# A change to a kernel

A Trainium2 kernel in raw Bass. Each change is traced through the code before it is run; then its result is given, and at the end why.

## The inputs

The reference program's inputs, by name, type and shape:

~~~text
x: float32 [2500, 256]
src: int32 [80000]
dst: int32 [80000]
L0_gnn_W_l: float32 [256, 256]
L0_gnn_W_r: float32 [256, 256]
L0_gnn_b_r: float32 [256]
L0_mix_Wq: float32 [256, 256]
L0_mix_bq: float32 [256]
L0_mix_Wk: float32 [256, 256]
L0_mix_bk: float32 [256]
L0_mix_Wv: float32 [256, 256]
L0_mix_bv: float32 [256]
L0_mix_Wo: float32 [256, 256]
L0_mix_bo: float32 [256]
L0_mix_W1: float32 [256, 1024]
L0_mix_b1: float32 [1024]
L0_mix_W2: float32 [1024, 256]
L0_mix_b2: float32 [256]
L0_mix_ln1_g: float32 [256]
L0_mix_ln1_b: float32 [256]
L0_mix_ln2_g: float32 [256]
L0_mix_ln2_b: float32 [256]
L0_ffn_attention_mask: float32 [8, 1, 1, 512]
L0_ffn_wr: float32 [256, 1]
L0_ffn_br: float32 [1]
L0_ffn_w1: float32 [256, 1024]
L0_ffn_b1: float32 [1024]
L0_ffn_w2: float32 [1024, 256]
L0_ffn_b2: float32 [256]
~~~

## The kernel

This version passes the check below. Parts that the changes do not touch are left out, as marked.

~~~python
import concourse.bass as bass
from concourse import mybir
from contextlib import ExitStack
P = 128
N = 2500
D = 256
DK = D // P
H = 1024
HK = H // P
HEADS = 8
DH = D // HEADS
HPC = P // DH
E = 80000
NT = -(-N // P)
LAST = N - (NT - 1) * P
ET = E // P
W = 16
WPB = P // W
NW = NT * WPB
HW_ = NW // 2
TPW = 6
KEYS = W * NT
EP = 125
EK = ET // EP
EPS = 1e-5
LO = 2.0 ** 11
KEEP = int(0.5 * N) - 1
ROWS = ["bk", "bv", "bo", "g1", "c1", "b2", "g2", "c2", "bg", "wr", "fb2"]
CW = P + HPC
class Tile:
    def __init__(self, n, j=None):
        self.n, self.j, self.par = n, j, n % 2
        self.i = n if j is None else j * 2 + n
        self.half = n // 2 if j is None else j + n // 2
    def back(self, k):
        return Tile(self.n - k, self.j)
    def real(self):
        return self.j is not None or 0 <= self.n < NT
    def done(self, per=1):
        if self.j is None:
            return per * max(0, min(self.n + 1, NT))
        return self.i * per + per
def steps(eng, total, body):
    for n in range(3):
        body(Tile(n))
    with eng.Fori(0, 8) as j:
        body(Tile(3, j))
        body(Tile(4, j))
    for n in range(19, total):
        body(Tile(n))
def wait(eng, sem, value):
    if not isinstance(value, int) or value > 0:
        eng.wait_ge(sem, value)
def wait_apart(eng, sem, value, met):
    if not isinstance(value, int):
        value = eng.snap(eng.to_reg(value))
    eng.wait_ge(*met)
    eng.wait_ge(sem, value)
class Chain:
    def __init__(self, eng, sem, per, tile=0):
        self.eng, self.sem, self.per, self.base, self.n = eng, sem, per, tile * per, 0
# ... lines 62 to 69 left out
def gps_layer(nc, x, src, dst, w_l, w_r, w_q, w_k, w_v, w_o, w_1, w_2, f_1, f_2, rows, cols, out,
              xq_d, xg_d, w_d):
    f32, f16, i32 = mybir.dt.float32, mybir.dt.float16, mybir.dt.int32
    ALU, ACT = mybir.AluOpType, mybir.ActivationFunctionType
    V, G, A, T = nc.vector, nc.gpsimd, nc.scalar, nc.tensor
    NR = len(ROWS)
    ctx = ExitStack()
    with ctx:
        def sb(name, shape, dt=f32):
            return ctx.enter_context(nc.sbuf_tensor(name, shape, dt))
        def over(held, at, shape, dt=f32):
            size, n = {f32: 4, i32: 4, f16: 2}[dt], 1
            for k in shape[1:]:
                n *= k
            end = at + -(-n * size // 4)
            v = held[0:shape[0], at:end].bitcast(dt)[:, 0:n] if dt != f32 else held[0:shape[0], at:end]
            if len(shape) == 3:
                v = v.rearrange("p (a b) -> p a b", a=shape[1])
            if len(shape) == 4:
                v = v.rearrange("p (a b c) -> p a b c", a=shape[1], b=shape[2])
            return v, end
        def sem(name):
            return ctx.enter_context(nc.semaphore(name))
# ... lines 93 to 96 left out
        yw_m = sb("yw", [P, NT * D])
# ... lines 98 to 105 left out
        rowt = sb("rowt", [P, NR * D + 1])
        colt = sb("colt", [P, DK + 2 * HK])
        ident = sb("ident", [P, P])
        same_head = sb("same_head", [P, P])
        head_of = sb("head_of", [P, HPC])
        before = sb("before", [P, P])
        iota_s = sb("iota_s", [P, P], f16)
        iota_k = sb("iota_k", [P, KEYS], f16)
        one16 = sb("one16", [P, 1], f16)
        ones = sb("ones", [P, P])
        scale_lo = sb("scale_lo", [P, 1])
        minus_half = sb("minus_half", [P, NT])
        win0 = sb("win0", [EP, NW])
        key0 = sb("key0", [HW_, 2])
        joff = sb("joff", [HW_, 2, TPW])
        row = {n: rowt[:, i * D:(i + 1) * D] for i, n in enumerate(ROWS)}
        br = rowt[:, NR * D:NR * D + 1]
        bq, b1c, fb1c = colt[:, 0:DK], colt[:, DK:DK + HK], colt[:, DK + HK:DK + 2 * HK]
        adj_m = sb("adj", [P, NT * P])
        adj = adj_m[:, :].bitcast(f16).rearrange("p (u c d) -> p u c d", u=2, c=NT)
        dlast, at = over(adj_m, 0, [EP, EK, P], i32)
        e_d, at = over(adj_m, at, [HW_, 2, TPW * P], i32)
        e_a, at = over(yw_m, 0, [HW_, 2, TPW * P], i32)
        e_b, at = over(yw_m, at, [HW_, 2, TPW * P], i32)
        e_c, at = over(yw_m, at, [HW_, 2, TPW * P], i32)
        dlastf = sb("dlastf", [EP, EK])
        passed = sb("passed", [EP, EK, NW], f16)
        first = sb("first", [HW_, 2])
        gidx = sb("gidx", [HW_, 2, TPW], i32)
        cov = sb("cov", [HW_, 1])
        covered = sb("covered", [P, 1])
        covered_m1 = sb("covered_m1", [P, 1])
        flag = sb("flag", [P, 1], i32)
        scol = sb("scol", [P, NW * TPW])
        kcol = sb("kcol", [P, NW * TPW])
        blk = sb("blk", [P, 2, 2, WPB * TPW])
        oh_m = sb("oh", [P, TPW * (P + KEYS)])
        oh_s, at = over(oh_m, 0, [P, 2, TPW * P], f16)
        oh_k, at = over(oh_m, at, [P, 2, TPW * KEYS], f16)
        oh_s = oh_s.rearrange("p u (j n) -> p u j n", j=TPW)
        oh_k = oh_k.rearrange("p u (j n) -> p u j n", j=TPW)
        sidx = sb("sidx", [P, 1], i32)
        didx = sb("didx", [P, 1], i32)
        dcol = sb("dcol", [P, 1])
        msg = sb("msg", [P, 2 * D], f16)
        stats = sb("stats", [P, NT, 6])
        mv = sb("mv", [P, NT, 2])
# ... lines 153 to 155 left out
        xs, at = over(hid_m, 0, [P, 2, D])
        lo32, at = over(hid_m, at, [P, D])
        xq, at = over(hid_m, at, [P, 2, 2, D])
        kb, at = over(oh_m, 0, [P, D])
        kmin, at = over(oh_m, at, [P, D])
        kexp, at = over(oh_m, at, [P, D])
        qb, at = over(oh_m, at, [P, D])
        qmin, at = over(oh_m, at, [P, D])
        qexp, at = over(oh_m, at, [P, D])
        kphi, at = over(oh_m, at, [P, 2, D])
        vv, at = over(oh_m, at, [P, 2, DK, P + 1])
        io_m = sb("io", [P, 6 * D])
        wkv, at = over(io_m, 0, [P, DK, 2 * D])
        wq, at = over(io_m, at, [P, DK, D])
        ksum = sb("ksum", [P, DK])
        kvm = sb("kvm", [P, DK, CW])
        qs, at = over(io_m, 0, [P, 2, D])
        xts, at = over(io_m, at, [P, 2, D])
        xin, at = over(io_m, at, [P, 2, D])
# ... lines 175 to 185 left out
        ht, at = over(hid_m, 0, [P, HK, P])
        gt, at = over(hid_m, at, [P, HK, P])
# ... lines 188 to 206 left out
        bank = [ctx.enter_context(nc.psum_tensor(f"bank{i}", [P, 512], f32)) for i in range(8)]
        pT, pKV, pQ, pAcc = bank[0:2], bank[2:4], bank[4:6], bank[6:8]
        pW, pG, pX, pN, pH, pY = bank[0:2], bank[2], bank[3], bank[4], bank[5:7], bank[7]
# ... lines 210 to 218 left out
        s_q = [sem(f"s_qload{i}") for i in range(2)]
        s_xt = [sem(f"s_xtload{i}") for i in range(2)]
        s_xi = [sem(f"s_xiload{i}") for i in range(2)]
        CH = NT // 4
        x_t = x[0:(NT - 1) * P, :].rearrange("(c p) f -> p c f", p=P)
        out_t = out[0:(NT - 1) * P, :].rearrange("(c p) f -> p c f", p=P)
        dst_t = dst.rearrange("(t e) -> t e", e=P)
        src_t = src.rearrange("(t e) -> t e", e=P)
        src_c = src.rearrange("(n a) -> n a", a=1)
        dst_c = dst.rearrange("(n a) -> n a", a=1)
        NCONST = 24
        block = ctx.enter_context(nc.Block())
        @block.sync
        def _(sp):
            sp.dma_start(dlast[:, :, :], dst.rearrange("(k p e) -> p k e", p=EP, e=P)).then_inc(s["dst_in"], 16)
            for i in range(4):
                n = min(CH * (i + 1), NT - 1)
                sp.dma_start(xn[:, CH * i:n, :], x_t[:, CH * i:n, :]).then_inc(s_x[i], 16)
            sp.wait_ge(s["pad"], 1)
            sp.dma_start(xn[0:LAST, NT - 1, :], x[N - LAST:N, :]).then_inc(s_x[3], 16)
            for w_sb, w_in in ((wo, w_o), (wl, w_l), (wrr, w_r), (w1, w_1), (w2, w_2), (f1, f_1), (f2, f_2)):
                sp.dma_start(w_sb[:, :, :], w_in.rearrange("(k p) n -> p k n", p=P)).then_inc(s["w_in"], 16)
            def store(st):
                t = st.back(1)
                if t.real():
                    sp.wait_ge(s["qphi"], t.done())
                    sp.dma_start(xq_d[t.i, :, :], xq[:, t.par, :, :].rearrange("p a f -> p (a f)")).then_inc(s_st[t.par], 16)
            steps(sp, NT + 1, store)
            for u in range(2):
                sp.wait_ge(s_st[u], 16 * NT // 2)
            sp.wait_ge(s["flag"], 1)
            fast = sp.value_load(flag[0:1, 0:1], min_val=0, max_val=1)
            with sp.If(fast == 0):
                sp.wait_ge(s["x16"], NT)
                sp.dma_start(xg_d.rearrange("(c p) f -> p c f", p=P), xn16[:, :, :]).then_inc(s["sx"], 16)
                with sp.Fori(0, ET) as e:
                    wait_apart(sp, s["sacc"], e + 1, (s["flag"], 1))
                    sp.dma_start(sidx[:, :], src_c[bass.ds(e * P, P), :]).then_inc(s["ssrc"], 16)
                    sp.dma_start(didx[:, :], dst_c[bass.ds(e * P, P), :]).then_inc(s["sdst"], 16)
            def load(st):
                t = st.back(-1) if st.n >= 0 else st
                def q_of(t):
                    if t.real():
                        wait(sp, s["num"], t.back(2).done())
                        sp.dma_start(qs[:, t.par, :], xq_d[t.i, :, D:2 * D]).then_inc(s_q[t.par], 16)
                if st.j is None and st.n == 0:
                    q_of(st)
                q_of(t)
                if st.real():
                    if st.back(2).real():
                        wait_apart(sp, s["OG"], st.back(2).done(), (s["flag"], 1))
                        wait_apart(sp, s["og"], st.back(2).done(), (s["flag"], 1))
                    sp.dma_start(xts[:, st.par, :], xq_d[st.i, :, 0:D]).then_inc(s_xt[st.par], 16)
                    if st.j is None and st.n == NT - 1:
                        sp.dma_start(xin[0:LAST, st.par, :], x[N - LAST:N, :]).then_inc(s_xi[st.par], 16)
                    else:
                        sp.dma_start(xin[:, st.par, :], x[bass.ds(st.i * P, P), :]).then_inc(s_xi[st.par], 16)
            steps(sp, NT, load)
            sp.wait_ge(s["wtc"], 1)
            sp.dma_start(w_d.rearrange("(c p) -> c p", p=P), wt[:, :]).then_inc(s["wd"], 16)
            sp.wait_ge(s["wd"], 16)
            sp.wait_ge(s["agg"], NT)
            sp.dma_start(wrow, w_d[0:N].partition_broadcast(P)).then_inc(s["wrow"], 16)
            for c in range(NT):
                sp.wait_ge(s["outs"], c + 1)
                if c < NT - 1:
                    sp.dma_start(out_t[:, c, :], xn[:, c, :]).then_inc(s["w_in"], 16)
                else:
                    sp.dma_start(out[N - LAST:N, :], xn[0:LAST, c, :]).then_inc(s["w_in"], 16)
            sp.wait_ge(s["w_in"], 16 * (7 + NT))
        @block.gpsimd
        def _(pool):
            link = Chain(pool, s["const"], NCONST)
            G.iota(win0[:, :], pattern=[[W, NW]], base=0, channel_multiplier=0,
                   allow_small_or_imprecise_dtypes=True).then_inc(s["eset"], 1)
            G.iota(key0[:, :], pattern=[[-KEYS * HW_, 2]], base=0, channel_multiplier=-KEYS,
                   allow_small_or_imprecise_dtypes=True).then_inc(s["eset"], 1)
            G.iota(joff[:, :, :], pattern=[[0, 2], [1, TPW]], base=0, channel_multiplier=0,
                   allow_small_or_imprecise_dtypes=True).then_inc(s["eset"], 1)
            G.memset(one16[:, :], 1.0).then_inc(s["eset"], 1)
            link(G.memset(minus_half[:, :], -0.5))
            link(G.memset(ident[:, :], 0.0))
            link(G.affine_select(out=ident[:, :], in_=ident[:, :], compare_op=ALU.not_equal, fill=1.0, base=0,
                                 pattern=[[-1, P]], channel_multiplier=1))
            for u in range(2):
                link(G.memset(vv[:, u, :, P:P + 1], 1.0))
            pool.wait_ge(s["idx"], 1)
            for h in range(2):
                for j in range(TPW):
                    for buf, tab in ((e_a, src_t), (e_b, dst_t)):
                        G.indirect_dma_start(buf[:, h, j * P:(j + 1) * P], None, tab[:, :],
                                             bass.IndirectOffsetOnAxis(ap=gidx[:, h, j:j + 1], axis=0)
                                             ).then_inc(s["gat"], 16)
            link(G.memset(ones[:, :], 1.0))
            link(G.memset(scale_lo[:, :], LO))
            link(G.iota(iota_s[:, :], pattern=[[1, P]], base=0, channel_multiplier=0,
                        allow_small_or_imprecise_dtypes=True))
            link(G.iota(iota_k[:, :], pattern=[[1, KEYS]], base=0, channel_multiplier=0,
                        allow_small_or_imprecise_dtypes=True))
            link(G.memset(same_head[:, :], 0.0))
            link(G.memset(head_of[:, :], 0.0))
            link(G.memset(before[:, :], 0.0))
            link(G.affine_select(out=before[:, :], in_=before[:, :], compare_op=ALU.is_ge, fill=1.0, base=0,
                                 pattern=[[1, P]], channel_multiplier=-1))
# ... lines 323 to 333 left out
            with pool.Fori(0, NT) as t:
# ... lines 335 to 340 left out
                c16(G.tensor_tensor(lo32[:, :], xt, hi, ALU.subtract), met=(s["var"], 1))
                G.tensor_tensor(lo, lo32[:, :], scale_lo[:, :].broadcast_to([P, D]), ALU.mult).then_inc(s["x16"], 1)
            pool.wait_ge(s["flag"], 1)
            fast = pool.value_load(flag[0:1, 0:1], min_val=0, max_val=1)
# ... lines 345 to 379 left out
        def _(act):
            act.dma_start(wkv[:, :, 0:D], w_k.rearrange("(k p) n -> p k n", p=P)).then_inc(s["wkv_in"], 16)
            act.dma_start(wkv[:, :, D:2 * D], w_v.rearrange("(k p) n -> p k n", p=P)).then_inc(s["wkv_in"], 16)
            act.dma_start(wq[:, :, :], w_q.rearrange("(k p) n -> p k n", p=P)).then_inc(s["wq_in"], 16)
            act.dma_start(colt[:, :], cols).then_inc(s["cols_in"], 16)
            act.dma_start(rowt[:, :], rows.partition_broadcast(P)).then_inc(s["rows_in"], 16)
            act.wait_ge(s["cols_in"], 16)
            def qkv(st):
                if st.real():
                    t = st
                    act.wait_ge(s["xT"], t.done())
                    wait(act, s["Q"], t.back(2).done())
                    if t.j is not None or t.n >= 2:
                        act.wait_ge(s_st[t.par], t.half * 16)
                    A.activation(xq[:, t.par, 0, :], pT[t.par][:, 0:D], ACT.Copy).then_inc(s["xTc"], 1)
                t = st.back(1)
                if t.real():
                    act.wait_ge(s["Q"], t.done())
                    wait(act, s["qphi"], t.back(1).done())
                    for m in range(DK):
                        i = A.activation(qb[:, m * P:(m + 1) * P], pQ[t.par][:, m * P:(m + 1) * P], ACT.Identity,
                                         bias=bq[:, m:m + 1])
                    i.then_inc(s["qb"], 1)
                    act.wait_ge(s["kmin"], t.done())
                    A.activation(kexp[:, :], kmin[:, :], ACT.Exp).then_inc(s["kexp"], 1)
                    act.wait_ge(s["qmin"], t.done())
                    A.activation(qexp[:, :], qmin[:, :], ACT.Exp).then_inc(s["qexp"], 1)
            steps(act, NT + 1, qkv)
            def adj_out(a, w):
                act.wait_ge(s["win"], a.i * WPB + w + 1)
                if w == 0:
                    wait(act, s["num"], a.back(2).done())
                A.activation(adj[:, a.par, :, w * W:(w + 1) * W],
                             pW[w % 2][:, 0:KEYS].rearrange("p (d c) -> p c d", c=NT), ACT.Copy).then_inc(s["Aev"], 1)
            def mix(st):
                a, t1, t2, t3 = st, st.back(1), st.back(2), st.back(3)
                if a.real():
                    adj_out(a, 0)
                if t2.real():
                    act.wait_ge(s["T2"], t2.done())
                    wait(act, s["W1"], t2.back(1).done(2))
                    A.activation(x1t[:, :, :].rearrange("p k q -> p (k q)"), pX[:, 0:D], ACT.Copy).then_inc(s["T2c"], 1)
                if a.real():
                    adj_out(a, 1)
                if t1.real():
                    act.wait_ge(s["T1"], t1.done())
                    wait(act, s["OG"], t1.back(1).done())
                    A.activation(at_t[:, :, :].rearrange("p k q -> p (k q)"), pX[:, :], ACT.Copy).then_inc(s["T1c"], 1)
                if t2.real():
                    wait(act, s["W2"], t2.back(1).done())
                    for m in range(HK):
                        act.wait_ge(s["W1"], t2.i * 2 + m // 4 + 1)
                        i = A.activation(ht[:, m, :], pH[m // 4][:, (m % 4) * P:(m % 4 + 1) * P], ACT.Relu,
                                         bias=b1c[:, m:m + 1])
                        if m % 4 == 3:
                            i.then_inc(s["rel"], 1)
                if a.real():
                    adj_out(a, 2)
                if t3.real():
                    act.wait_ge(s["T3"], t3.done())
                    wait(act, s["F1"], t3.back(1).done(2))
                    A.activation(x2t[:, :, :].rearrange("p k q -> p (k q)"), pX[:, 0:D], ACT.Copy).then_inc(s["T3c"], 1)
                if a.real():
                    adj_out(a, 3)
                    adj_out(a, 4)
                if t3.real():
                    wait(act, s["F2"], t3.back(1).done())
                    for m in range(HK):
                        act.wait_ge(s["F1"], t3.i * 2 + m // 4 + 1)
                        i = A.activation(gt[:, m, :], pH[m // 4][:, (m % 4) * P:(m % 4 + 1) * P],
                                         ACT.Gelu_apprx_tanh, bias=fb1c[:, m:m + 1])
                        if m % 4 == 3:
                            i.then_inc(s["gel"], 1)
                if a.real():
                    for w in (5, 6, 7):
                        adj_out(a, w)
            steps(act, NT + 3, mix)
        @block.vector
        def _(dve):
            link = Chain(dve, s["vset"], 40)
            V.memset(xn[LAST // 32 * 32:P, NT - 1, :], 0.0).then_inc(s["pad"], 1)
            dve.wait_ge(s["dst_in"], 16)
            link(V.tensor_copy(dlastf[:, :], dlast[:, :, P - 1]))
            dve.wait_ge(s["eset"], 4)
            for k in range(EK):
                i = V.tensor_scalar(passed[:, k, :], win0[:, :], dlastf[:, k:k + 1], None, ALU.is_gt)
            i.then_inc(s["epass"], 1)
            dve.wait_ge(s["cnt"], 1)
            link(V.tensor_scalar(first[:, :], pT[0][0:HW_, 0:2], float(ET - TPW), None, ALU.min))
            V.tensor_tensor(gidx[:, :, :], joff[:, :, :], first[:, :].unsqueeze(2).broadcast_to([HW_, 2, TPW]),
                            ALU.add).then_inc(s["idx"], 1)
            for q in range(4):
                dve.wait_ge(s_x[q], 16 if q < 3 else 32)
                for c in range(CH * q, CH * (q + 1)):
                    i = V.bn_stats(stats[:, c, :], xn[:, c, :])
            link(i)
            for c in range(NT):
# ... lines 477 to 481 left out
            def qkv(st):
                if st.real():
# ... lines 484 to 487 left out
                    wait(dve, s["xT"], t.back(2).done())
                    V.tensor_scalar(xs[:, t.par, :], xt, m, r, ALU.subtract, ALU.mult).then_inc(s["xs_ready"], 1)
                    V.tensor_scalar(xt, xt, m, r, ALU.subtract, ALU.mult).then_inc(s["xn_ready"], 1)
                t = st.back(1)
                if t.real():
                    dve.wait_ge(s["KV"], t.done())
                    wait(dve, s["kphi"], t.back(1).done())
                    V.tensor_tensor(kb[:, :], pKV[t.par][:, 0:D], row["bk"], ALU.add).then_inc(s["kc"], 1)
                    wait(dve, s["acc"], t.back(2).done())
                    V.tensor_tensor(vv[:, t.par, :, 0:P], pKV[t.par][:, D:2 * D].rearrange("p (k f) -> p k f", k=DK),
                                    row["bv"].rearrange("p (k f) -> p k f", k=DK), ALU.add).then_inc(s["kvb"], 1)
                    dve.wait_ge(s["kc"], t.done())
                    V.tensor_scalar(kmin[:, :], kb[:, :], 0.0, None, ALU.min).then_inc(s["kmin"], 1)
                    dve.wait_ge(s["qb"], t.done())
                    wait(dve, s["qphi"], t.back(1).done())
                    V.tensor_scalar(qmin[:, :], qb[:, :], 0.0, None, ALU.min).then_inc(s["qmin"], 1)
                    dve.wait_ge(s["kexp"], t.done())
                    V.scalar_tensor_tensor(out=kphi[:, t.par, :], in0=kb[:, :], scalar=0.0, in1=kexp[:, :],
                                           op0=ALU.max, op1=ALU.add).then_inc(s["kphi"], 1)
                    dve.wait_ge(s["qexp"], t.done())
                    if t.j is not None or t.n >= 2:
                        dve.wait_ge(s_st[t.par], t.half * 16)
                    V.scalar_tensor_tensor(out=xq[:, t.par, 1, :], in0=qb[:, :], scalar=0.0, in1=qexp[:, :],
                                           op0=ALU.max, op1=ALU.add).then_inc(s["qphi"], 1)
            steps(dve, NT + 1, qkv)
            dve.wait_ge(s["acc"], NT)
            dve.wait_ge(s["const"], NCONST)
            for k in range(DK):
                V.tensor_tensor(kvm[:, k, 0:P], pAcc[k][:, 0:P], same_head[:, :], ALU.mult)
                i = V.tensor_copy(ksum[:, k:k + 1], pAcc[k][:, P:P + 1])
            link(i)
            for k in range(DK):
                i = V.tensor_scalar(kvm[:, k, P:CW], head_of[:, :], ksum[:, k:k + 1], None, ALU.mult)
            i.then_inc(s["kvm"], 1)
            dve.wait_ge(s["gat"], 16 * 4 * TPW)
            e_f = [e[:, :, :].bitcast(f32) for e in (e_a, e_b, e_c, e_d)]
            link(V.tensor_scalar(e_c[:, :, :], e_a[:, :, :], 7, None, ALU.logical_shift_right))
            link(V.tensor_scalar(e_d[:, :, :], e_a[:, :, :], P - 1, None, ALU.bitwise_and))
            link(V.tensor_copy(e_f[0], e_d[:, :, :]))
            for h in range(2):
                i = V.tensor_scalar(e_f[3][:, h, :], e_b[:, h, :], float(NT), key0[:, h:h + 1], ALU.mult, ALU.add)
            link(i)
            link(V.tensor_tensor(e_f[3], e_f[3], e_c[:, :, :], ALU.add))
            link(V.tensor_scalar(e_f[1], e_f[3], 0.0, None, ALU.is_ge))
            V.scalar_tensor_tensor(out=e_f[2].rearrange("p a b -> p (a b)"),
                                   in0=e_f[3].rearrange("p a b -> p (a b)"), scalar=float(KEYS),
                                   in1=e_f[1].rearrange("p a b -> p (a b)"),
                                   op0=ALU.is_lt, op1=ALU.mult, accum_out=cov[:, :]).then_inc(s["cov"], 1)
            dve.wait_ge(s["tot"], 1)
            link(V.tensor_scalar(covered[:, :], pQ[0][:, 0:1], float(E), None, ALU.is_equal))
            link(V.tensor_scalar(covered_m1[:, :], covered[:, :], -1.0, None, ALU.add))
            V.tensor_copy(flag[:, :], covered[:, :]).then_inc(s["flag"], 1)
            dve.wait_ge(s["etr"], 1)
            for h in range(2):
                o = [c[:, :].rearrange("p (h w j) -> p h j w", h=2, j=TPW)[:, h, :, :] for c in (scol, kcol)]
                V.tensor_copy(o[0], pT[h][:, 0:TPW * HW_].rearrange("p (j w) -> p j w", j=TPW))
                i = V.tensor_scalar(o[1], pKV[h][:, 0:TPW * HW_].rearrange("p (j w) -> p j w", j=TPW),
                                    covered[:, :], covered_m1[:, :], ALU.mult, ALU.add)
            link(i)
            i_last = i
            dve.wait_ge(s["flag"], 1)
            fast = dve.value_load(flag[0:1, 0:1], min_val=0, max_val=1)
            with dve.If(fast == 0):
                V.memset(dcol[:, :], 0.0).then_inc(s["sacc"], 1)
                dve.wait_ge(s["sacc"], 1)
                with dve.Fori(0, ET) as e:
                    dve.wait_ge(s["sdst"], (e + 1) * 16)
                    V.tensor_copy(dcol[:, :], didx[:, :]).then_inc(s["sc"], 1)
                    with dve.Fori(0, NT) as b:
                        n = e * (4 * NT + 1) + b * 4 + 1
                        dve.wait_ge(s["sc"], n)
                        V.tensor_scalar(oh_s[:, 0, 0, :], iota_s[:, :], dcol[:, :], None, ALU.is_equal).then_inc(s["soh"], 1)
                        dve.wait_ge(s["smm"], e * NT + b + 1)
                        ab = acc[:, bass.ds(b, 1), :].rearrange("p a f -> p (a f)")
                        db = dacc[:, bass.ds(b, 1)]
                        V.tensor_tensor(ab, pG[:, 0:D], ab, ALU.add).then_inc(s["sc"], 1)
                        dve.wait_ge(s["sc"], n + 1)
                        V.scalar_tensor_tensor(out=ab, in0=pG[:, D:2 * D], scalar=1 / LO, in1=ab, op0=ALU.mult,
                                               op1=ALU.add).then_inc(s["sc"], 1)
                        V.tensor_tensor(db, pN[:, 0:1], db, ALU.add).then_inc(s["sc"], 1)
                        V.tensor_scalar(dcol[:, :], dcol[:, :], -float(P), None, ALU.add).then_inc(s["sc"], 1)
                    dve.wait_ge(s["sc"], (e + 1) * (4 * NT + 1))
                    V.tensor_copy(dcol[:, :], didx[:, :]).then_inc(s["sacc"], 1)
            def one_hots(a, w):
                if w == 0:
                    bc = Chain(dve, s["blkc"], 1, a.i)
                    for n, c in enumerate((scol, kcol)):
                        i = V.tensor_copy(blk[:, a.par, n, :], c[:, bass.ds(a.i * (WPB * TPW), WPB * TPW)])
                    bc(i)
                if w >= 2 or a.j is not None or a.n > 0:
                    dve.wait_ge(s["win"], a.i * WPB + w - 1)
                for j in range(TPW):
                    q = w * TPW + j
                    V.tensor_scalar(oh_s[:, w % 2, j, :], iota_s[:, :], blk[:, a.par, 0, q:q + 1], None, ALU.is_equal)
                    i = V.tensor_scalar(oh_k[:, w % 2, j, :], iota_k[:, :], blk[:, a.par, 1, q:q + 1], None, ALU.is_equal)
                i.then_inc(s["oh"], 1)
            def heads_and_mean(t):
                lk = Chain(dve, s["atc"], 5, t.i)
                dve.wait_ge(s["num"], t.done())
                state = pN[:, 0:DK * CW].rearrange("p (k c) -> p k c", k=DK)
                V.tensor_tensor(deg[:, 0:1], pN[:, DK * CW:DK * CW + 1], dacc[:, bass.ds(t.i, 1)], ALU.add)
                lk(V.tensor_scalar(den[:, 0, :].rearrange("p (k h) -> p k h", k=DK), state[:, :, P:CW], 1e-6, None,
                                   ALU.add))
                V.tensor_scalar(deg[:, 1:2], deg[:, 0:1], 1.0, None, ALU.max)
                lk(V.reciprocal(den[:, 1, :], den[:, 0, :]))
                lk(V.reciprocal(deg[:, 2:3], deg[:, 1:2]))
                wait(dve, s["T1"], t.back(1).done())
                V.tensor_tensor(at_in[:, 2:4, :].rearrange("p k (h f) -> p k h f", h=HPC),
                                state[:, :, 0:P].rearrange("p k (h f) -> p k h f", h=HPC),
                                den[:, 1, :].rearrange("p (k h) -> p k h", k=DK).unsqueeze(3).broadcast_to(
                                    [P, DK, HPC, DH]), ALU.mult).then_inc(s["att"], 1)
                dve.wait_ge(s["agg"], t.done())
                lk(V.tensor_tensor(agg1[:, :], pG[:, 0:D], acc[:, bass.ds(t.i, 1), :].rearrange("p a f -> p (a f)"),
                                   ALU.add))
                V.scalar_tensor_tensor(out=agg1[:, :], in0=pG[:, D:2 * D], scalar=1 / LO, in1=agg1[:, :],
                                       op0=ALU.mult, op1=ALU.add).then_inc(s["aggr"], 1)
                dve.wait_ge(s["aggr"], t.done())
                lk(V.tensor_scalar(at_in[:, 0:2, :].rearrange("p k f -> p (k f)"), agg1[:, :], deg[:, 2:3], None,
                                   ALU.mult))
            def statistics(lk, n, r, out_sem):
                lk(V.bn_stats(bn[:, n, :], r), met=(s["kvm"], 1))
                lk(V.bn_aggr(mvs[:, n, :], bn[:, n, :]))
                V.tensor_scalar(ves[:, n:n + 1], mvs[:, n, 1:2], EPS, None, ALU.add).then_inc(out_sem, 1)
# ... lines 611 to 621 left out
            def norm1(t):
                dve.wait_ge(s["r1"], t.done())
                wait(dve, s["x1"], t.back(1).done())
                V.tensor_scalar(x1a[:, :], r1[:, :], mvs[:, 0, 0:1], rs[:, 0:1], ALU.subtract, ALU.mult).then_inc(s["x1c"], 1)
# ... lines 626 to 635 left out
            def norm2(t):
                dve.wait_ge(s["r2"], t.done())
                wait(dve, s["x2"], t.back(1).done())
                V.tensor_scalar(z1[:, :], r2[:, :], mvs[:, 1, 0:1], rs[:, 1:2], ALU.subtract, ALU.mult).then_inc(s["z1"], 1)
            def stats3(t):
                lk = Chain(dve, s["ln3c"], 2, t.i)
                dve.wait_ge(s["x2"], t.done())
                statistics(lk, 2, x2[:, :], s["ve3"])
# ... lines 644 to 662 left out
            def mix(st):
                a, t1, t2, t3 = st, st.back(1), st.back(2), st.back(3)
                if t1.real():
                    heads_and_mean(t1)
                if a.real():
                    one_hots(a, 2)
                    one_hots(a, 3)
                if t1.real():
                    after_attention(t1)
                if a.real():
                    one_hots(a, 4)
                if t1.real():
                    norm1(t1)
                if t2.real():
                    after_ff(t2)
                if a.real():
                    one_hots(a, 5)
                if t2.real():
                    norm2(t2)
                if a.real():
                    one_hots(a, 6)
                if t2.real():
                    stats3(t2)
                if a.real():
                    one_hots(a, 7)
                if t2.real():
                    norm3(t2)
                if t3.real():
                    routed(t3)
                b = st.back(-1)
                if b.real():
                    one_hots(b, 0)
                    one_hots(b, 1)
# ... lines 696 to 701 left out
            dve.wait_ge(s["wrow"], 16)
            dve.wait_ge(s["base"], NT)
            rl = Chain(dve, s["rankc"], 5 * NT)
            rl(V.memset(cnt[:, :, :], 0.0))
            for c in range(NT):
# ... lines 707 to 718 left out
                rl(V.tensor_scalar(sel[:, c:c + 1], cnt2[:, 1, c:c + 1], float(KEEP), None, ALU.is_lt))
                V.scalar_tensor_tensor(out=xn[:, c, :], in0=yw[:, c, :], scalar=sel[:, c:c + 1], in1=xn[:, c, :],
                                       op0=ALU.mult, op1=ALU.add).then_inc(s["outs"], 1)
        @block.tensor
        def _(pe):
            pe.wait_ge(s["epass"], 1)
            for h in range(2):
                for k in range(EK):
                    i = T.matmul(pT[0][0:HW_, h:h + 1], passed[:, k, h * HW_:(h + 1) * HW_], one16[0:EP, :],
                                 start=(k == 0), stop=(k == EK - 1))
            i.then_inc(s["cnt"], 1)
            pe.wait_ge(s["idx"], 1)
            pe.wait_ge(s["const"], 5)
            pe.wait_ge(s["wkv_in"], 32)
            pe.wait_ge(s["wq_in"], 16)
# ... lines 734 to 760 left out
                        i = T.matmul(pAcc[k][:, 0:P + 1], kphi[0:r, t.par, k * P:(k + 1) * P], vv[0:r, t.par, k, :],
                                     start=(t.j is None and t.n == 0), stop=(t.j is None and t.n == NT - 1))
                    i.then_inc(s["acc"], 1)
            steps(pe, NT + 2, qkv)
            pe.wait_ge(s["cov"], 1)
            pe.wait_ge(s["const"], NCONST)
            T.matmul(pQ[0][:, 0:1], ones[0:HW_, :], cov[:, :], start=True, stop=True).then_inc(s["tot"], 1)
            for h in range(2):
                for j in range(TPW):
                    for bk, e in ((pT[h], e_a), (pKV[h], e_d)):
                        i = T.transpose(bk[:, j * HW_:(j + 1) * HW_], e[:, h, j * P:(j + 1) * P].bitcast(f32),
                                        ident[0:HW_, 0:HW_])
            i.then_inc(s["etr"], 1)
            pe.wait_ge(s["flag"], 1)
            fast = pe.value_load(flag[0:1, 0:1], min_val=0, max_val=1)
            with pe.If(fast == 0):
                with pe.Fori(0, ET) as e:
                    wait_apart(pe, s["sg"], (e + 1) * 16, (s["flag"], 1))
                    with pe.Fori(0, NT) as b:
                        pe.wait_ge(s["soh"], e * NT + b + 1)
                        T.matmul(pG[:, :], oh_s[:, 0, 0, :], msg[:, :], start=True, stop=True)
                        T.matmul(pN[:, 0:1], oh_s[:, 0, 0, :], one16[:, :], start=True, stop=True).then_inc(s["smm"], 1)
            pe.wait_ge(s["w_in"], 16 * 7)
            pe.wait_ge(s["kvm"], 1)
            pe.wait_ge(s["x16"], NT)
            pe.wait_ge(s["vset"], 14)
            def window(a, w):
                pe.wait_ge(s["oh"], a.i * WPB + w + 1)
                if w >= 2 or a.j is not None or a.n > 0:
                    pe.wait_ge(s["Aev"], a.i * WPB + w - 1)
                for j in range(TPW):
                    i = T.matmul(pW[w % 2][:, 0:KEYS], oh_s[:, w % 2, j, :], oh_k[:, w % 2, j, :],
                                 start=(j == 0), stop=(j == TPW - 1))
                i.then_inc(s["win"], 1)
            def to_hidden(w_sb, xt, out_sem):
                for m in range(HK):
                    for k in range(DK):
                        i = T.matmul(pH[m // 4][:, (m % 4) * P:(m % 4 + 1) * P], w_sb[:, k, m * P:(m + 1) * P],
                                     xt[:, k, :], start=(k == 0), stop=(k == DK - 1))
                    if m % 4 == 3:
                        i.then_inc(out_sem, 1)
            def from_hidden(w_sb, h, in_sem, t, out_sem):
                for m in range(HK):
                    pe.wait_ge(in_sem, t.i * 2 + m // 4 + 1)
                    i = T.matmul(pY[:, 0:D], h[:, m, :], w_sb[:, m, :], start=(m == 0), stop=(m == HK - 1))
                i.then_inc(out_sem, 1)
            def mix(st):
# ... lines 808 to 840 left out
                if t1.real():
                    pe.wait_ge(s["T1c"], t1.done())
                    pe.wait_ge(s_xt[t1.par], (t1.half + 1) * 16)
                    for k in range(DK):
                        T.matmul(pN[:, 0:D], at_t[:, 2 + k, :], wo[:, k, :], start=(k == 0), stop=(k == DK - 1))
# ... lines 846 to 866 left out
                if t3.real():
                    wait(pe, s["y1"], st.back(2).done())
                    wait(pe, s["y2"], t3.back(1).done())
                    from_hidden(f2, gt, s["gel"], t3, s["F2"])
                if a.real():
                    window(a, 7)
                    pe.wait_ge(s["Aev"], a.i * WPB + WPB)
                    wait(pe, s["aggr"], a.back(1).done())
                    for c in range(NT):
                        i = T.matmul(pG[:, :], adj[:, a.par, c, :], xn16[:, c, :], start=(c == 0), stop=(c == NT - 1))
                    i.then_inc(s["agg"], 1)
                    wait(pe, s["og"], a.back(1).done())
                    for c in range(NT):
                        T.matmul(pN[:, DK * CW:DK * CW + 1], adj[:, a.par, c, :], one16[:, :], start=(c == 0),
                                 stop=(c == NT - 1))
                    pe.wait_ge(s_q[a.par], (a.half + 1) * 16)
                    for k in range(DK):
                        i = T.matmul(pN[:, k * CW:(k + 1) * CW], qs[:, a.par, k * P:(k + 1) * P], kvm[:, k, :],
# ... lines 885 to 888 left out
            pe.wait_ge(s["T3c"], NT)
            T.transpose(pX[0:NT, 0:P], wall[:, :], ident[:, :]).then_inc(s["wt"], 1)
def kernel(**inputs):
    import numpy as np
# ... lines 893 to 908 left out
    for name, v in given:
        v = np.ascontiguousarray(v)
        arrays["in_" + name] = v
        args.append(nc.dram_tensor("in_" + name, v.shape, mybir.dt.from_np(v.dtype), kind="ExternalInput").ap())
    args.append(nc.dram_tensor("out_0", (N, D), mybir.dt.float32, kind="ExternalOutput").ap())
    args.append(nc.dram_tensor("xq_d", (NT, P, 2 * D), mybir.dt.float32, kind="Internal").ap())
    args.append(nc.dram_tensor("xg_d", (NT * P, 2 * D), mybir.dt.float16, kind="Internal").ap())
    args.append(nc.dram_tensor("w_d", (NT * P,), mybir.dt.float32, kind="Internal").ap())
# ... lines 917 to 920 left out
~~~

## The check

Each version is built for the chip and then run in the instruction-level simulator with its race detector on. The run must end, and the outputs must be finite and agree with the reference within bounds. A version can fail by a data race, a semaphore race, a deadlock, NaN or inf, wrong values, a read of memory that it has not written, or a refusal by the build. The simulator fills memory that was never written with NaN and refuses most reads of bytes that still belong to an earlier tile. The race detector takes semaphore waits and drains, with what follows from them, as order. Queue order serves between TensorE's matmuls and transposes, except in the row-tile case below; on another engine it does not order a compute instruction's write after an earlier compute instruction's read, whatever the distance. It also counts as data races, when nothing orders them, two engines on one PSUM bank and 32-partition quadrant, reads included; two matmuls from different row tiles of one tiling mode into one bank and quadrant; and two Pool instructions in which different Q7 cores both read or both write the same 16 partitions, the cores being counted from each operand's start partition. A wait on an engine's compute instruction covers its earlier compute instructions. Most reads of SBUF or PSUM bytes last written under another tensor's name are refused, padding included.

## Change 1, to the kernel above

~~~diff
--- before.py
+++ after.py
@@ -14,14 +14,19 @@
 NT = -(-N // P)
 LAST = N - (NT - 1) * P
 ET = E // P
-W = 16
+W = 8
 WPB = P // W
 NW = NT * WPB
-HW_ = NW // 2
-TPW = 6
+WG = 4
+GW = NW // WG
+TPW = 3
+RUN = TPW * P
+ER = 32
 KEYS = W * NT
+PPB = WPB // 2
+TPP = 2 * TPW
 EP = 125
-EK = ET // EP
+EK = E // ER // EP
 EPS = 1e-5
 LO = 2.0 ** 11
 KEEP = int(0.5 * N) - 1
@@ -109,41 +114,37 @@
         same_head = sb("same_head", [P, P])
         head_of = sb("head_of", [P, HPC])
         before = sb("before", [P, P])
-        iota_s = sb("iota_s", [P, P], f16)
-        iota_k = sb("iota_k", [P, KEYS], f16)
+        iota = sb("iota", [P, KEYS, TPP], f16)
         one16 = sb("one16", [P, 1], f16)
         ones = sb("ones", [P, P])
         scale_lo = sb("scale_lo", [P, 1])
         minus_half = sb("minus_half", [P, NT])
-        win0 = sb("win0", [EP, NW])
-        key0 = sb("key0", [HW_, 2])
-        joff = sb("joff", [HW_, 2, TPW])
+        win0 = sb("win0", [EP, NW], f16)
+        key0 = sb("key0", [GW, WG])
         row = {n: rowt[:, i * D:(i + 1) * D] for i, n in enumerate(ROWS)}
         br = rowt[:, NR * D:NR * D + 1]
         bq, b1c, fb1c = colt[:, 0:DK], colt[:, DK:DK + HK], colt[:, DK + HK:DK + 2 * HK]
         adj_m = sb("adj", [P, NT * P])
         adj = adj_m[:, :].bitcast(f16).rearrange("p (u c d) -> p u c d", u=2, c=NT)
-        dlast, at = over(adj_m, 0, [EP, EK, P], i32)
-        e_d, at = over(adj_m, at, [HW_, 2, TPW * P], i32)
-        e_a, at = over(yw_m, 0, [HW_, 2, TPW * P], i32)
-        e_b, at = over(yw_m, at, [HW_, 2, TPW * P], i32)
-        e_c, at = over(yw_m, at, [HW_, 2, TPW * P], i32)
+        dlast, at = over(adj_m, 0, [EP, EK, ER], i32)
+        e_d, at = over(adj_m, at, [GW, WG, RUN], i32)
+        passed, at = over(yw_m, 0, [EP, EK, NW], f16)
+        e_a, at = over(yw_m, 0, [GW, WG, RUN], i32)
+        e_b, at = over(yw_m, at, [GW, WG, RUN], i32)
+        e_c, at = over(yw_m, at, [GW, WG, RUN], i32)
         dlastf = sb("dlastf", [EP, EK])
-        passed = sb("passed", [EP, EK, NW], f16)
-        first = sb("first", [HW_, 2])
-        gidx = sb("gidx", [HW_, 2, TPW], i32)
-        cov = sb("cov", [HW_, 1])
+        gidx = sb("gidx", [GW, WG], i32)
+        cov = sb("cov", [GW, 1])
         covered = sb("covered", [P, 1])
         covered_m1 = sb("covered_m1", [P, 1])
         flag = sb("flag", [P, 1], i32)
-        scol = sb("scol", [P, NW * TPW])
-        kcol = sb("kcol", [P, NW * TPW])
-        blk = sb("blk", [P, 2, 2, WPB * TPW])
-        oh_m = sb("oh", [P, TPW * (P + KEYS)])
-        oh_s, at = over(oh_m, 0, [P, 2, TPW * P], f16)
-        oh_k, at = over(oh_m, at, [P, 2, TPW * KEYS], f16)
-        oh_s = oh_s.rearrange("p u (j n) -> p u j n", j=TPW)
-        oh_k = oh_k.rearrange("p u (j n) -> p u j n", j=TPW)
+        scol = sb("scol", [P, NW * TPW], f16)
+        kcol = sb("kcol", [P, NW * TPW], f16)
+        blk = sb("blk", [P, 2, 2, WPB * TPW], f16)
+        oh_m = sb("oh", [P, 2688])
+        oh_s, at = over(oh_m, 0, [P, 2, P, TPP], f16)
+        oh_k, at = over(oh_m, at, [P, 2, KEYS, TPP], f16)
+        oh_e, _ = over(oh_m, 0, [P, P], f16)
         sidx = sb("sidx", [P, 1], i32)
         didx = sb("didx", [P, 1], i32)
         dcol = sb("dcol", [P, 1])
@@ -222,15 +223,15 @@
         CH = NT // 4
         x_t = x[0:(NT - 1) * P, :].rearrange("(c p) f -> p c f", p=P)
         out_t = out[0:(NT - 1) * P, :].rearrange("(c p) f -> p c f", p=P)
-        dst_t = dst.rearrange("(t e) -> t e", e=P)
-        src_t = src.rearrange("(t e) -> t e", e=P)
+        dst_r = dst.rearrange("(t e) -> t e", e=ER)
+        src_r = src.rearrange("(t e) -> t e", e=ER)
         src_c = src.rearrange("(n a) -> n a", a=1)
         dst_c = dst.rearrange("(n a) -> n a", a=1)
-        NCONST = 24
+        NCONST = 23
         block = ctx.enter_context(nc.Block())
         @block.sync
         def _(sp):
-            sp.dma_start(dlast[:, :, :], dst.rearrange("(k p e) -> p k e", p=EP, e=P)).then_inc(s["dst_in"], 16)
+            sp.dma_start(dlast[:, :, :], dst.rearrange("(p k e) -> p k e", p=EP, e=ER)).then_inc(s["dst_in"], 16)
             for i in range(4):
                 n = min(CH * (i + 1), NT - 1)
                 sp.dma_start(xn[:, CH * i:n, :], x_t[:, CH * i:n, :]).then_inc(s_x[i], 16)
@@ -291,9 +292,7 @@
             link = Chain(pool, s["const"], NCONST)
             G.iota(win0[:, :], pattern=[[W, NW]], base=0, channel_multiplier=0,
                    allow_small_or_imprecise_dtypes=True).then_inc(s["eset"], 1)
-            G.iota(key0[:, :], pattern=[[-KEYS * HW_, 2]], base=0, channel_multiplier=-KEYS,
-                   allow_small_or_imprecise_dtypes=True).then_inc(s["eset"], 1)
-            G.iota(joff[:, :, :], pattern=[[0, 2], [1, TPW]], base=0, channel_multiplier=0,
+            G.iota(key0[:, :], pattern=[[-KEYS * GW, WG]], base=0, channel_multiplier=-KEYS,
                    allow_small_or_imprecise_dtypes=True).then_inc(s["eset"], 1)
             G.memset(one16[:, :], 1.0).then_inc(s["eset"], 1)
             link(G.memset(minus_half[:, :], -0.5))
@@ -303,17 +302,13 @@
             for u in range(2):
                 link(G.memset(vv[:, u, :, P:P + 1], 1.0))
             pool.wait_ge(s["idx"], 1)
-            for h in range(2):
-                for j in range(TPW):
-                    for buf, tab in ((e_a, src_t), (e_b, dst_t)):
-                        G.indirect_dma_start(buf[:, h, j * P:(j + 1) * P], None, tab[:, :],
-                                             bass.IndirectOffsetOnAxis(ap=gidx[:, h, j:j + 1], axis=0)
-                                             ).then_inc(s["gat"], 16)
+            for g in range(WG):
+                for buf, tab in ((e_a, src_r), (e_b, dst_r)):
+                    G.indirect_dma_start(buf[:, g, :], None, tab[:, :],
+                                         bass.IndirectOffsetOnAxis(ap=gidx[:, g:g + 1], axis=0)).then_inc(s["gat"], 16)
             link(G.memset(ones[:, :], 1.0))
             link(G.memset(scale_lo[:, :], LO))
-            link(G.iota(iota_s[:, :], pattern=[[1, P]], base=0, channel_multiplier=0,
-                        allow_small_or_imprecise_dtypes=True))
-            link(G.iota(iota_k[:, :], pattern=[[1, KEYS]], base=0, channel_multiplier=0,
+            link(G.iota(iota[:, :, :], pattern=[[1, KEYS], [0, TPP]], base=0, channel_multiplier=0,
                         allow_small_or_imprecise_dtypes=True))
             link(G.memset(same_head[:, :], 0.0))
             link(G.memset(head_of[:, :], 0.0))
@@ -406,11 +401,11 @@
                     A.activation(qexp[:, :], qmin[:, :], ACT.Exp).then_inc(s["qexp"], 1)
             steps(act, NT + 1, qkv)
             def adj_out(a, w):
-                act.wait_ge(s["win"], a.i * WPB + w + 1)
+                act.wait_ge(s["win"], a.i * PPB + w + 1)
                 if w == 0:
                     wait(act, s["num"], a.back(2).done())
-                A.activation(adj[:, a.par, :, w * W:(w + 1) * W],
-                             pW[w % 2][:, 0:KEYS].rearrange("p (d c) -> p c d", c=NT), ACT.Copy).then_inc(s["Aev"], 1)
+                A.activation(adj[:, a.par, :, w * 2 * W:(w + 1) * 2 * W],
+                             pW[w % 2][:, 0:2 * KEYS].rearrange("p (d c) -> p c d", c=NT), ACT.Copy).then_inc(s["Aev"], 1)
             def mix(st):
                 a, t1, t2, t3 = st, st.back(1), st.back(2), st.back(3)
                 if a.real():
@@ -459,15 +454,13 @@
             link = Chain(dve, s["vset"], 40)
             V.memset(xn[LAST // 32 * 32:P, NT - 1, :], 0.0).then_inc(s["pad"], 1)
             dve.wait_ge(s["dst_in"], 16)
-            link(V.tensor_copy(dlastf[:, :], dlast[:, :, P - 1]))
-            dve.wait_ge(s["eset"], 4)
+            link(V.tensor_copy(dlastf[:, :], dlast[:, :, ER - 1]))
+            dve.wait_ge(s["eset"], 3)
             for k in range(EK):
                 i = V.tensor_scalar(passed[:, k, :], win0[:, :], dlastf[:, k:k + 1], None, ALU.is_gt)
             i.then_inc(s["epass"], 1)
             dve.wait_ge(s["cnt"], 1)
-            link(V.tensor_scalar(first[:, :], pT[0][0:HW_, 0:2], float(ET - TPW), None, ALU.min))
-            V.tensor_tensor(gidx[:, :, :], joff[:, :, :], first[:, :].unsqueeze(2).broadcast_to([HW_, 2, TPW]),
-                            ALU.add).then_inc(s["idx"], 1)
+            V.tensor_scalar(gidx[:, :], pT[0][0:GW, 0:WG], float((E - RUN) // ER), None, ALU.min).then_inc(s["idx"], 1)
             for q in range(4):
                 dve.wait_ge(s_x[q], 16 if q < 3 else 32)
                 for c in range(CH * q, CH * (q + 1)):
@@ -519,13 +512,13 @@
             for k in range(DK):
                 i = V.tensor_scalar(kvm[:, k, P:CW], head_of[:, :], ksum[:, k:k + 1], None, ALU.mult)
             i.then_inc(s["kvm"], 1)
-            dve.wait_ge(s["gat"], 16 * 4 * TPW)
+            dve.wait_ge(s["gat"], 16 * 2 * WG)
             e_f = [e[:, :, :].bitcast(f32) for e in (e_a, e_b, e_c, e_d)]
             link(V.tensor_scalar(e_c[:, :, :], e_a[:, :, :], 7, None, ALU.logical_shift_right))
             link(V.tensor_scalar(e_d[:, :, :], e_a[:, :, :], P - 1, None, ALU.bitwise_and))
             link(V.tensor_copy(e_f[0], e_d[:, :, :]))
-            for h in range(2):
-                i = V.tensor_scalar(e_f[3][:, h, :], e_b[:, h, :], float(NT), key0[:, h:h + 1], ALU.mult, ALU.add)
+            for g in range(WG):
+                i = V.tensor_scalar(e_f[3][:, g, :], e_b[:, g, :], float(NT), key0[:, g:g + 1], ALU.mult, ALU.add)
             link(i)
             link(V.tensor_tensor(e_f[3], e_f[3], e_c[:, :, :], ALU.add))
             link(V.tensor_scalar(e_f[1], e_f[3], 0.0, None, ALU.is_ge))
@@ -539,10 +532,11 @@
             V.tensor_copy(flag[:, :], covered[:, :]).then_inc(s["flag"], 1)
             dve.wait_ge(s["etr"], 1)
             for h in range(2):
-                o = [c[:, :].rearrange("p (h w j) -> p h j w", h=2, j=TPW)[:, h, :, :] for c in (scol, kcol)]
-                V.tensor_copy(o[0], pT[h][:, 0:TPW * HW_].rearrange("p (j w) -> p j w", j=TPW))
-                i = V.tensor_scalar(o[1], pKV[h][:, 0:TPW * HW_].rearrange("p (j w) -> p j w", j=TPW),
-                                    covered[:, :], covered_m1[:, :], ALU.mult, ALU.add)
+                half = slice(h * 2 * GW * TPW, (h + 1) * 2 * GW * TPW)
+                o = [c[:, half].rearrange("p (g w j) -> p g j w", g=2, j=TPW) for c in (scol, kcol)]
+                in_ = [b[h][:, 0:2 * GW * TPW].rearrange("p (g j w) -> p g j w", g=2, j=TPW) for b in (pT, pKV)]
+                V.tensor_copy(o[0], in_[0])
+                i = V.tensor_scalar(o[1], in_[1], covered[:, :], covered_m1[:, :], ALU.mult, ALU.add)
             link(i)
             i_last = i
             dve.wait_ge(s["flag"], 1)
@@ -556,7 +550,7 @@
                     with dve.Fori(0, NT) as b:
                         n = e * (4 * NT + 1) + b * 4 + 1
                         dve.wait_ge(s["sc"], n)
-                        V.tensor_scalar(oh_s[:, 0, 0, :], iota_s[:, :], dcol[:, :], None, ALU.is_equal).then_inc(s["soh"], 1)
+                        V.tensor_scalar(oh_e[:, :], iota[:, 0:P, 0], dcol[:, :], None, ALU.is_equal).then_inc(s["soh"], 1)
                         dve.wait_ge(s["smm"], e * NT + b + 1)
                         ab = acc[:, bass.ds(b, 1), :].rearrange("p a f -> p (a f)")
                         db = dacc[:, bass.ds(b, 1)]
@@ -575,11 +569,10 @@
                         i = V.tensor_copy(blk[:, a.par, n, :], c[:, bass.ds(a.i * (WPB * TPW), WPB * TPW)])
                     bc(i)
                 if w >= 2 or a.j is not None or a.n > 0:
-                    dve.wait_ge(s["win"], a.i * WPB + w - 1)
-                for j in range(TPW):
-                    q = w * TPW + j
-                    V.tensor_scalar(oh_s[:, w % 2, j, :], iota_s[:, :], blk[:, a.par, 0, q:q + 1], None, ALU.is_equal)
-                    i = V.tensor_scalar(oh_k[:, w % 2, j, :], iota_k[:, :], blk[:, a.par, 1, q:q + 1], None, ALU.is_equal)
+                    dve.wait_ge(s["win"], a.i * PPB + w - 1)
+                for c, (oh, n) in enumerate(((oh_s, P), (oh_k, KEYS))):
+                    of_pair = blk[:, a.par, c, w * TPP:(w + 1) * TPP].unsqueeze(1).broadcast_to([P, n, TPP])
+                    i = V.tensor_tensor(oh[:, w % 2, :, :], iota[:, 0:n, :], of_pair, ALU.is_equal)
                 i.then_inc(s["oh"], 1)
             def heads_and_mean(t):
                 lk = Chain(dve, s["atc"], 5, t.i)
@@ -722,9 +715,9 @@
         @block.tensor
         def _(pe):
             pe.wait_ge(s["epass"], 1)
-            for h in range(2):
+            for g in range(WG):
                 for k in range(EK):
-                    i = T.matmul(pT[0][0:HW_, h:h + 1], passed[:, k, h * HW_:(h + 1) * HW_], one16[0:EP, :],
+                    i = T.matmul(pT[0][0:GW, g:g + 1], passed[:, k, g * GW:(g + 1) * GW], one16[0:EP, :],
                                  start=(k == 0), stop=(k == EK - 1))
             i.then_inc(s["cnt"], 1)
             pe.wait_ge(s["idx"], 1)
@@ -764,12 +757,13 @@
             steps(pe, NT + 2, qkv)
             pe.wait_ge(s["cov"], 1)
             pe.wait_ge(s["const"], NCONST)
-            T.matmul(pQ[0][:, 0:1], ones[0:HW_, :], cov[:, :], start=True, stop=True).then_inc(s["tot"], 1)
-            for h in range(2):
+            T.matmul(pQ[0][:, 0:1], ones[0:GW, :], cov[:, :], start=True, stop=True).then_inc(s["tot"], 1)
+            for g in range(WG):
                 for j in range(TPW):
-                    for bk, e in ((pT[h], e_a), (pKV[h], e_d)):
-                        i = T.transpose(bk[:, j * HW_:(j + 1) * HW_], e[:, h, j * P:(j + 1) * P].bitcast(f32),
-                                        ident[0:HW_, 0:HW_])
+                    for bk, e in ((pT[g // 2], e_a), (pKV[g // 2], e_d)):
+                        col = (g % 2 * TPW + j) * GW
+                        i = T.transpose(bk[:, col:col + GW], e[:, g, j * P:(j + 1) * P].bitcast(f32),
+                                        ident[0:GW, 0:GW])
             i.then_inc(s["etr"], 1)
             pe.wait_ge(s["flag"], 1)
             fast = pe.value_load(flag[0:1, 0:1], min_val=0, max_val=1)
@@ -778,19 +772,20 @@
                     wait_apart(pe, s["sg"], (e + 1) * 16, (s["flag"], 1))
                     with pe.Fori(0, NT) as b:
                         pe.wait_ge(s["soh"], e * NT + b + 1)
-                        T.matmul(pG[:, :], oh_s[:, 0, 0, :], msg[:, :], start=True, stop=True)
-                        T.matmul(pN[:, 0:1], oh_s[:, 0, 0, :], one16[:, :], start=True, stop=True).then_inc(s["smm"], 1)
+                        T.matmul(pG[:, :], oh_e[:, :], msg[:, :], start=True, stop=True)
+                        T.matmul(pN[:, 0:1], oh_e[:, :], one16[:, :], start=True, stop=True).then_inc(s["smm"], 1)
             pe.wait_ge(s["w_in"], 16 * 7)
             pe.wait_ge(s["kvm"], 1)
             pe.wait_ge(s["x16"], NT)
-            pe.wait_ge(s["vset"], 14)
+            pe.wait_ge(s["vset"], 13)
             def window(a, w):
-                pe.wait_ge(s["oh"], a.i * WPB + w + 1)
+                pe.wait_ge(s["oh"], a.i * PPB + w + 1)
                 if w >= 2 or a.j is not None or a.n > 0:
-                    pe.wait_ge(s["Aev"], a.i * WPB + w - 1)
-                for j in range(TPW):
-                    i = T.matmul(pW[w % 2][:, 0:KEYS], oh_s[:, w % 2, j, :], oh_k[:, w % 2, j, :],
-                                 start=(j == 0), stop=(j == TPW - 1))
+                    pe.wait_ge(s["Aev"], a.i * PPB + w - 1)
+                for h in range(2):
+                    for j in range(TPW):
+                        i = T.matmul(pW[w % 2][:, h * KEYS:(h + 1) * KEYS], oh_s[:, w % 2, :, h * TPW + j],
+                                     oh_k[:, w % 2, :, h * TPW + j], start=(j == 0), stop=(j == TPW - 1))
                 i.then_inc(s["win"], 1)
             def to_hidden(w_sb, xt, out_sem):
                 for m in range(HK):
@@ -870,7 +865,7 @@
                     from_hidden(f2, gt, s["gel"], t3, s["F2"])
                 if a.real():
                     window(a, 7)
-                    pe.wait_ge(s["Aev"], a.i * WPB + WPB)
+                    pe.wait_ge(s["Aev"], a.i * PPB + PPB)
                     wait(pe, s["aggr"], a.back(1).done())
                     for c in range(NT):
                         i = T.matmul(pG[:, :], adj[:, a.par, c, :], xn16[:, c, :], start=(c == 0), stop=(c == NT - 1))
~~~

### Trace

1. Hunks in order.
- Constants: W 8, WPB 16, NW 320, WG 4, GW 80, TPW 3, RUN 384, ER 32, KEYS 160, PPB 8, TPP 6, EK 20.
- Buffers: `iota` replaces two tables. `win0`, `scol`, `kcol` and `blk` become f16. `passed` moves onto `yw_m`. `oh_s` and `oh_k` get the tile index innermost. `oh_e` is new. `first` and `joff` go.
- DRAM views: rows of 32 edges. NCONST is 23, and the `dlast` load is re-laid.
- Pool: one eset iota is removed, there are 8 gathers in place of 24, and one iota in place of two.
- ScalarE: `adj_out` copies 320 columns per pair.
- VectorE: `eset` 3, direct `gidx`, `gat` 128, four key0 columns, new column reorder, `oh_e`, two `tensor_tensor` per pair.
- TensorE: four count groups, `ones[0:GW]`, transposes by g, `oh_e`, `vset` 13, `window` with two groups, `Aev` by PPB.

2. Overlay sizes. `adj_m` has 2560 words; `dlast` takes 20*32 = 640 and `e_d` 4*384 = 1536, ending at 2176. `yw_m` has 5120 words; `e_a`, `e_b`, `e_c` end at 4608, and `passed` takes 20*320/2 = 3200. `oh_m` has 2688 words, as before (6*448); `oh_s` is 768 and `oh_k` 960, ending at 1728. The attention overlays end at 1536 + 512 + 516 = 2564. All fit. Across the tensors, SBUF use drops: `iota` adds 1024 bytes net, while separate `passed` (1600) and half of `scol` and `kcol` (3840) go.

3. Is `passed` overwritten while TensorE still reads it? The gathers write `e_a` and `e_b` over it. Pool first runs `pool.wait_ge(s["idx"], 1)`; `idx` comes from the `gidx` write, which follows `dve.wait_ge(s["cnt"], 1)`, and `cnt` is on the last count matmul. The reads are therefore complete. VectorE writes `e_c` later still, behind `gat`. The underlying tensor is `yw_m` throughout.

4. Row counting. `(p k e)` gives 125*20*32 = 80000, and a sum over p and k does not care about order. `win0` reaches 8*319 = 2552; f16 is exact for integers to 2048 and for even ones to 4096, so all multiples of 8 are exact. TensorE writes `pT[0][0:80, g]`, each of four columns in a closed group of 20 matmuls. Does the next group's start damage an earlier column? The Trainium skill's PSUM page says that the first flag clears bits and not data, and the earlier groups have finished.

5. `gidx` is min(count, (80000-384)//32 = 2488), an integer in fp32, written as i32 from a PSUM read. Removing `first` takes away one link and its dependency, since the scalar min writes the result directly. The last row start gives 2488*32 + 384 = 80000, the exact end of the table.

6. Is the gather legal? `buf[:, g, :]` is [80, 384] while `tab` rows have 32 elements. Formerly both were 128. If the index scales by the row length of 32 and the transfer length follows the destination, each partition gets 384 contiguous edges starting at the row. The Trainium skill does not say how a builder treats a destination longer than a table row. The index bound in step 5 agrees with the contiguous reading. A refusal stays possible; nothing printed shows one. The count is 4*2 = 8 gathers, or 128, which matches `16 * 2 * WG`.

7. Coverage. A window of 8 nodes averages 256 edges; a run has 384, at least 353 after misalignment. An overflow only sets the flag to 0 and takes the slow path. Each edge in its own window has a key 20*(dst-8w) + chunk in [0,160), counted once, so the total E can still be met.

8. Semaphores. `eset`: win0, key0, one16 = 3. `const`: one link fewer, 24 to 23; the wait for 5 is met by minus_half, ident, affine_select and two vv memsets, unchanged. `vset`: removing `first` takes 14 to 13. The printed links are dlastf, bn_stats, ksum, three integer steps, key multiply, add, is_ge, covered, covered_m1, final copy: 12, so the omitted lines 477-481 would supply one. That is consistent with the old 14. Absolute `vset` waits in omitted lines cannot be seen.

9. Transposes. Columns are (g%2*3+j)*80 + 0..79, the last ending at 480 within 512. Source [80,128], output [128,80], identity [80,80]. VectorE reads `(g j w)` and writes `(g w j)`, so the destination index is ((2h+g)*80+w)*3+j = window*3+j. Each access has partition plus three free dimensions. `in_` reads banks after `etr`.

10. Does f16 spoil `kcol`? Magnitudes stay below 51040, under 65504, so no infinity arises. Values in 0..159 are exact, and larger or negative ones cannot round into that range. Uncovered gives 0*x - 1 = -1, which matches nothing. `scol` is 0..127.

11. One-hots. For pair w, `blk[..., w*6:(w+1)*6]` is broadcast to [P, n, 6] against `iota[:, 0:n, :]`, whose value is the middle index. Both inputs start at partition 0. `iota` is on the const chain, and VectorE waited for NCONST before. Only the second instruction increments `oh`; it covers the first. At a=0, w=2 the wait is win 1, at a=0, w=7 win 6, at a=19, w=7 win 158: each is pair w-2 completed, so that buffer half is free.

12. `window`: lhsT is [128,128] with step 6, rhs [128,160] with step 6. Group h=0 fills columns 0..159 and finishes its three tiles before h=1 starts on 160..319. The clear leaves finished data. TensorE waits on `Aev` at a.i*8+w-1, so pair w-2 has been copied from the same bank. The last pair needs Aev 160, and ScalarE issues 8 per block over 20 blocks, exactly 160.

13. `adj_out`: 320 columns as `(d c)` with c=20 gives d=16. Column h*160 + d*20 + c maps to destination h*8+d, placed at w*16; eight pairs fill 128. Full aggregation still waits for all eight.

14. `blk` reuse: block a+2 overwrites block a's half. The preceding one-hot waits on `win`, and TensorE reached those after `oh`, so the old VectorE reads are complete. The slow path's `oh_e` is written before `soh` and rewritten only after `smm`; its [128,128] shape suits both matmuls.

15. The omitted parts of `mix` and `qkv` hold lines that cannot be judged here. The riskiest new access is the 384-wide gather over 32-element rows, with `float((E - RUN) // ER)` keeping it inside the table. The other new reuse, `passed` under `e_a`, is closed by `pool.wait_ge(s["idx"], 1)`. No certain fault was found, so the forecast is a pass, with a builder refusal of the gather as the main residual risk.

Verdict before the run: it passes the check (chance of passing: 80 in 100).

### Result

The version passed the check.

## Why change 1 passed

A near version deadlocked:

~~~text
DeadlockException: Deadlock detected!
simulate(): machine quiescent with 41 timeline(s) still parked — deadlock:
  core 0 I-143: parked on SemWait { wait: SyncWait { sync_type: semaphore, id: 146, ant_name: Some("s_num"), wait_mode: sem_ge_imm, wait_value: Some(1), wait_reg: None }, receive_overhead_ns: 0 }
  core 0 I-1482: parked on SemWait { wait: SyncWait { sync_type: semaphore, id: 143, ant_name: Some("s_win"), wait_mode: sem_ge_imm, wait_value: Some(1), wait_reg: None }, receive_overhead_ns: 7 }
[cut]
~~~

From that version to this one:

~~~diff
--- before.py
+++ after.py
@@ -778,5 +778,5 @@
             pe.wait_ge(s["kvm"], 1)
             pe.wait_ge(s["x16"], NT)
-            pe.wait_ge(s["vset"], 14)
+            pe.wait_ge(s["vset"], 13)
             def window(a, w):
                 pe.wait_ge(s["oh"], a.i * PPB + w + 1)
~~~

The easiest break is a counted wait. The change replaces `link(V.tensor_scalar(first[:, :], ...` by a `gidx` write that increments `idx`, so the VectorE chain on `vset` makes one increment fewer. TensorE waits for the whole chain before `window`. The old target was 14. The change lowers it to `pe.wait_ge(s["vset"], 13)`, which keeps it right.

The new text prints 12 `vset` links. The left-out lines must supply the thirteenth, and the run bears this out: 13 is reached.

The near version differs only in keeping 14, and it deadlocks. Its message shows a wait for `s_win` at 1. Two first waits fit it: ScalarE's first `adj_out`, where `a.i * PPB + w + 1` is 1, and VectorE's `one_hots(a, 2)` of block 0, where `a.i * PPB + w - 1` is 1. The only printed increment of `win` stands in `window`, behind the TensorE wait. It also shows a wait for `s_num` at 1, likely in SP's `load` for tile 2; VectorE stops at its first `win` wait, before it reaches `heads_and_mean`. The stuck `vset` wait is not in the printed part of the message, so its place at the root is read from the one differing line.

The deciding rule comes from the code: a wait for a value that the increments never reach does not end. The other recounted totals agree: `eset` 3, `gat` 16 * 8 = 128, and `Aev` 8 per block over 20 blocks, 160.

The trace in hindsight. The forecast was right. Step 8 decided it: one link removed takes the target from 14 to 13. It rested on the left-out lines for one of the 13 increments, and the two runs settle that count.

Step 12 is false in "The last pair needs Aev 160". `window` for a.i = 19, w = 7 waits for 152 + 6 = 158; 160 is the wait before the aggregation matmuls.

Step 6 guessed how the 384-wide destination reads 32-element table rows. The result settles that the build accepts it and that the check's values hold. Step 15 ranked that gather as the main risk and did not name the `vset` count. What the gather does on a chip is not run.

To carry over. When a change removes an instruction that increments a counted semaphore, recount the chain and check that every wait with a fixed total on it that counts the removed increment, on the other engines too, falls by the same number.
